# A change to a kernel

A Trainium2 kernel in Tile for eight cores. Each change is traced through the code before it is run; then its result is given, and at the end why.

## The kernel

This version passes the check below. Lines that stand in the diff are not repeated here, as marked.

~~~python
import numpy as np
from concourse import mybir
import concourse.bass as bass
# ... lines 4 to 13 stand in the diff
        "ctx_1024": (("core_a", "core_b"), None, None),
    }
def _constants():
# ... lines 17 to 30 stand in the diff
        onesm[:, q, 16 * q : 16 * q + 16] = 1
        for j in range(4):
# ... lines 33 to 45 stand in the diff
        parts.append(v)
    return np.concatenate(parts, 1).astype(np.float16), off
def kernel(tc, ins, outs):
    nc = tc.nc
    ctab, coff = _constants()
    cdram = nc.inline_tensor(ctab, name="ctab")
# ... lines 52 to 394 stand in the diff
            cc.remote_dma_broadcast_einops(
                every[:], mine[:].rearrange("p t d -> p (t d)"), remote_sem=recv, repeat="R p f -> S p R f"
            )
            cc.wait_inc(recv, 16, acquire=[every[:]])
        od = outs[0][:].rearrange("b (h t p) d -> p (b h) t d", h=2, t=4)
        ev = every[:].rearrange("p r (t d) -> p r t d", t=4)
        for r in range(8):
            eng = nc.sync if r % 2 == 0 else nc.scalar
            eng.dma_start(out=od[:, r], in_=ev[:, r])
~~~

## The check

Each version is built for the chip and then run in the instruction-level simulator with its race detector on. The run must end, and the outputs must be finite and agree with the reference within bounds. A version can fail by a data race, a semaphore race, a deadlock, NaN or inf, wrong values, a read of memory that it has not written, or a refusal by the build. The simulator fills memory that was never written with NaN and refuses most reads of bytes that still belong to an earlier tile. Tile gives a tile its slot at its first write; tiles of one tag take their slots in the order in which the code first writes them, while other ready work may be reordered; a deadlock over slots is found when the kernel is built.

## Change 1, to the kernel above

~~~diff
--- before.py
+++ after.py
@@ -4,10 +4,13 @@
 F16 = mybir.dt.float16
 BF = mybir.dt.bfloat16
 F32 = mybir.dt.float32
+I32 = mybir.dt.int32
 A = mybir.ActivationFunctionType
 OP = mybir.AluOpType
+AX = mybir.AxisListType
 NK = 154
 NR = NK - 128
+H = 256
 def input_shard_spec():
     return {
         "x": (("core_a", "core_b"), "hbm", None),
@@ -17,14 +20,13 @@
     c = {}
     eye = np.eye(128)
     blk = np.kron(np.eye(8), np.ones((16, 16))) / 16.0
+    p = np.arange(128)
     c["ident"] = eye
     c["center"] = eye - blk
+    c["quad"] = (p[:, None] // 32 == np.arange(4)[None, :]).astype(np.float64)
+    c["par"] = ((p[:, None] // 16) % 2 == np.arange(2)[None, :]).astype(np.float64)
+    c["one"] = (p[:, None] % 32 == 16 - 16 * np.arange(2)[None, :]).astype(np.float64)
     c["blk"] = blk
-    p = np.arange(128)
-    quad = (p[:, None] // 32 == np.arange(4)[None, :]).astype(np.float64)
-    par = ((p[:, None] // 16) % 2 == np.arange(2)[None, :]).astype(np.float64)
-    c["quad"] = quad
-    c["par"] = par
     onesm = np.zeros((128, 2, 32))
     onesr = np.zeros((128, 2, 128))
     for q in range(2):
@@ -33,13 +35,7 @@
             onesr[32 * j : 32 * j + NR, q, 32 * j + 16 * q : 32 * j + 16 * q + 16] = 1
     c["onesm"] = onesm.reshape(128, 64)
     c["onesr"] = onesr.reshape(128, 256)
-    sel = np.zeros((128, 8, 128))
-    for e in range(8):
-        sel[e, e, :] = 1
-    c["sel"] = sel.reshape(128, 1024)
-    c["ones"] = np.ones((128, 128))
-    off, parts = {}, []
-    o = 0
+    off, parts, o = {}, [], 0
     for k, v in c.items():
         off[k] = (o, v.shape[1])
         o += v.shape[1]
@@ -52,343 +48,411 @@
     x_d = ins["x"][0]
     ctx_d = ins["ctx_1024"][0]
     g = lambda n: ins["L0_" + n]
-    with tc.sbuf_pool(name="sb", bufs=1) as sb:
+    PE, ACT, DVE, POOL = nc.tensor, nc.scalar, nc.vector, nc.gpsimd
+    with tc.sbuf_pool(name="sb", bufs=1) as sb, tc.psum_pool(name="ps", bufs=1) as ps:
         T = lambda shape, dt, name: sb.tile(shape, dt, name=name)
+        R = lambda shape, dt, name, bufs=2: sb.tile(shape, dt, name=name, tag=name, bufs=bufs)
+        PS = lambda name: ps.tile([128, 2, 512], F32, name=name, tag="s", bufs=2)
+        PM = lambda shape, dt, name: ps.tile(shape, dt, name=name, tag="m", bufs=2)
+        PA = lambda shape, dt, name, tag: ps.tile(shape, dt, name=name, tag=tag, bufs=1)
         cst = T([128, ctab.shape[1]], F16, "cst")
         def C(name, lo=0, hi=None):
             o, w = coff[name]
             return cst[:, o + lo : o + (w if hi is None else hi)]
+        nc.scalar.preload_act_table_set("natural_log_exp_and_others")
         x = T([128, 4, 256], BF, "x")
-        cx = T([128, 2, 256], BF, "cx")
+        cx = T([77, 2, 256], BF, "cx")
         wq = T([128, 2, 256], BF, "wq")
         wk = T([128, 2, 256], BF, "wk")
         wv = T([128, 2, 256], BF, "wv")
         wp = T([128, 2, 256], BF, "wp")
-        nc.sync.dma_start(out=x[:], in_=x_d.rearrange("(t p) d -> p t d", p=128))
-        nc.scalar.dma_start(out=cst[:], in_=cdram[:])
-        nc.sync.dma_start(out=wq[:], in_=g("xattn_Wq")[:].rearrange("(c p) d -> p c d", p=128))
-        nc.sync.dma_start(out=cx[:, 0, :], in_=ctx_d[0:128, :])
-        nc.sync.dma_start(out=cx[:NR, 1, :], in_=ctx_d[128:NK, :])
-        nc.sync.dma_start(out=wk[:], in_=g("xattn_Wk")[:].rearrange("(c p) d -> p c d", p=128))
         gb = T([128, 2], BF, "gb")
+        gr = T([1, 32], BF, "gr")
+        bp = T([128, 256], BF, "bp")
+        wr = T([128, 2, 8], BF, "wr")
+        eb = T([128, 8], BF, "eb")
+        wgu = T([128, 9, 2, 384], BF, "wgu")
+        wd = T([128, 9, 2, 256], BF, "wd")
+        w2 = lambda n: g(n)[:].rearrange("(c p) d -> p c d", p=128)
+        ks = lambda w: w.rearrange("(c p) f -> p c f", p=128)
+        s1 = coff["blk"][0]
+        nc.sync.dma_start(out=wk[:], in_=w2("xattn_Wk"))
+        nc.scalar.dma_start(out=cst[:, :s1], in_=cdram[:, :s1])
+        nc.gpsimd.dma_start(out=cx[:], in_=ctx_d[:, :].rearrange("(p k) d -> p k d", k=2))
+        nc.sync.dma_start(out=wq[:], in_=w2("xattn_Wq"))
+        nc.scalar.dma_start(out=x[:], in_=x_d.rearrange("(t p) d -> p t d", p=128))
+        nc.sync.dma_start(out=cst[:, s1:], in_=cdram[:, s1:])
         with nc.allow_non_contiguous_dma(reason="16 layer-norm scales, one per partition"):
-            for r in range(8):
-                pass
             nc.gpsimd.dma_start(
-                out=gb[:, 0:1],
-                in_=g("xattn_ln_g")[:].unsqueeze(0).unsqueeze(2).broadcast_to([8, 16, 1]),
+                out=gb[:, 0:1], in_=g("xattn_ln_g")[:].unsqueeze(0).unsqueeze(2).broadcast_to([8, 16, 1])
             )
             nc.gpsimd.dma_start(
-                out=gb[:, 1:2],
-                in_=g("xattn_ln_b")[:].unsqueeze(0).unsqueeze(2).broadcast_to([8, 16, 1]),
+                out=gb[:, 1:2], in_=g("xattn_ln_b")[:].unsqueeze(0).unsqueeze(2).broadcast_to([8, 16, 1])
             )
-        nc.sync.dma_start(out=wv[:], in_=g("xattn_Wv")[:].rearrange("(c p) d -> p c d", p=128))
-        nc.sync.dma_start(out=wp[:], in_=g("xattn_Wp")[:].rearrange("(c p) d -> p c d", p=128))
-        bp = T([1, 256], BF, "bp")
-        nc.sync.dma_start(out=bp[:], in_=g("xattn_bp")[:].unsqueeze(0))
-        wr = T([128, 2, 8], BF, "wr")
-        nc.sync.dma_start(out=wr[:], in_=g("ffn_W_gate_router")[:].rearrange("(c p) e -> p c e", p=128))
-        eb = T([128, 8], BF, "eb")
-        nc.gpsimd.dma_start(out=eb[:], in_=g("ffn_expert_bias")[:].partition_broadcast(128))
-        wgu = T([128, 9, 2, 384], BF, "wgu")
-        wd0 = T([128, 9, 256], BF, "wd0")
-        wd1 = T([64, 9, 256], BF, "wd1")
-        ks = lambda w: w.rearrange("(c p) f -> p c f", p=128)
+        nc.sync.dma_start(out=gr[:, 0:16], in_=g("xattn_ln_g")[:].unsqueeze(0))
+        nc.sync.dma_start(out=gr[:, 16:32], in_=g("xattn_ln_b")[:].unsqueeze(0))
+        nc.sync.dma_start(out=wv[:], in_=w2("xattn_Wv"))
+        nc.sync.dma_start(out=wp[:], in_=w2("xattn_Wp"))
+        nc.sync.dma_start(out=bp[:], in_=g("xattn_bp")[:].partition_broadcast(128))
+        nc.sync.dma_start(out=wr[:], in_=ks(g("ffn_W_gate_router")[:]))
+        nc.sync.dma_start(out=eb[:], in_=g("ffn_expert_bias")[:].partition_broadcast(128))
         nc.sync.dma_start(out=wgu[:, 8, :, 0:192], in_=ks(g("ffn_Wg_s")[:]))
         nc.sync.dma_start(out=wgu[:, 8, :, 192:256], in_=ks(g("ffn_Wu_s")[:, 128:192]))
         nc.sync.dma_start(out=wgu[:, 8, :, 256:384], in_=ks(g("ffn_Wu_s")[:, 0:128]))
-        nc.sync.dma_start(out=wd0[:, 8, :], in_=g("ffn_Wd_s")[0:128, :])
-        nc.sync.dma_start(out=wd1[:, 8, :], in_=g("ffn_Wd_s")[128:192, :])
+        nc.sync.dma_start(out=wd[:, 8, 0, :], in_=g("ffn_Wd_s")[0:128, :])
+        nc.sync.dma_start(out=wd[0:64, 8, 1, :], in_=g("ffn_Wd_s")[128:192, :])
         for e in range(8):
             nc.sync.dma_start(out=wgu[:, e, :, 0:192], in_=ks(g("ffn_Wg")[e]))
             nc.sync.dma_start(out=wgu[:, e, :, 192:256], in_=ks(g("ffn_Wu")[e][:, 128:192]))
             nc.sync.dma_start(out=wgu[:, e, :, 256:384], in_=ks(g("ffn_Wu")[e][:, 0:128]))
-        nc.sync.dma_start(out=wd0[:, 0:8, :], in_=g("ffn_Wd")[:, 0:128, :].rearrange("e p d -> p e d"))
-        nc.sync.dma_start(out=wd1[:, 0:8, :], in_=g("ffn_Wd")[:, 128:192, :].rearrange("e p d -> p e d"))
-        gbf = T([128, 2], F32, "gbf")
-        nc.vector.tensor_copy(gbf[:], gb[:])
+        nc.sync.dma_start(out=wd[:, 0:8, 0, :], in_=g("ffn_Wd")[:, 0:128, :].rearrange("e p d -> p e d"))
+        nc.sync.dma_start(out=wd[0:64, 0:8, 1, :], in_=g("ffn_Wd")[:, 128:192, :].rearrange("e p d -> p e d"))
+        warm = T([128, 512], F16, "warm")
+        DVE.memset(warm[:], 0.0)
+        pwarm = PS("pwarm")
+        for i in range(8):
+            PE.matmul(pwarm[:, i % 2, :], warm[:, 0:128], warm[:], start=True, stop=True)
+        eps = T([128, 1], F32, "eps")
+        DVE.memset(eps[:], 1e-5)
+        POOL.memset(wd[64:128, :, 1, :], 0.0)
+        ctxT = T([128, 2, 160], BF, "ctxT")
+        krem = T([128, 2, 2, 4, 32], F16, "krem")
+        vm = T([128, 2, 8, 2, 16], F16, "vm")
+        vr = T([128, 2, 2, 4, 2, 16], F16, "vr")
+        h1s = [T([128, H], F16, f"h1_{i}") for i in range(3)]
+        POOL.memset(ctxT[:], 0.0)
+        POOL.memset(krem[:], 0.0)
+        POOL.memset(vm[:], 0.0)
+        POOL.memset(vr[:], 0.0)
+        for t in h1s:
+            POOL.memset(t[:], 0.0)
+        ident, center, quad = C("ident"), C("center"), C("quad")
+        msk = T([128, 2, 2], F32, "msk_par")
+        DVE.tensor_copy(msk[:, 0, :], C("par"))
+        DVE.tensor_copy(msk[:, 1, :], C("one"))
+        gq = T([128, 2, 2], F32, "gq")
+        bk = T([128, 2], F32, "bk")
+        for i in range(2):
+            DVE.tensor_tensor(gq[:, i, :], msk[:, 0, :], gb[:, i : i + 1].broadcast_to([128, 2]), OP.mult)
+        DVE.tensor_tensor(bk[:], gq[:, 1, :], msk[:, 1, :], OP.add)
         ebf = T([128, 8], F32, "ebf")
-        nc.vector.tensor_copy(ebf[:], eb[:])
-        eps = T([128, 1], F32, "eps")
-        nc.vector.memset(eps[:], 1e-5)
+        DVE.tensor_copy(ebf[:], eb[:])
+        gsq = T([1, 32], F32, "gsq")
+        lim = T([1, 4], F32, "lim")
+        big = T([1, 1], I32, "big")
+        DVE.tensor_tensor(gsq[:], gr[:], gr[:], OP.mult)
+        DVE.tensor_reduce(lim[:, 0:1], gsq[:, 0:16], AX.X, OP.max)
+        DVE.tensor_reduce(lim[:, 1:2], gsq[:, 16:32], AX.X, OP.add)
+        DVE.scalar_tensor_tensor(lim[:, 2:3], lim[:, 0:1], 16.0, lim[:, 1:2], OP.mult, OP.add)
+        DVE.tensor_scalar(lim[:, 3:4], lim[:, 2:3], 75.0, None, OP.is_le)
+        DVE.tensor_scalar(big[:], lim[:, 3:4], -1.0, 1.0, OP.mult, OP.add)
+        def turn(src, mat, name, copy, dt=F16):
+            dst = T([128, 2, 256], dt, name)
+            pt = PM([128, 2, 256], F32, "pt")
+            for cc in range(2):
+                for oc in range(2):
+                    PE.matmul(
+                        pt[:, cc, oc * 128 : oc * 128 + 128], src[:, oc, cc * 128 : cc * 128 + 128], mat,
+                        start=True, stop=True,
+                    )
+            copy(dst[:], pt[:])
+            return dst
+        wkT = turn(wk, center, "wkT", ACT.copy)
+        ptc = PM([128, 2, 2, 77], F32, "ptc")
+        for cc in range(2):
+            for kc in range(2):
+                PE.matmul(
+                    ptc[:, cc, kc, :], cx[:, kc, cc * 128 : cc * 128 + 128], ident[0:77, 0:77], start=True, stop=True
+                )
+        DVE.tensor_copy(ctxT[:, :, 0:NK], ptc[:].rearrange("p c k m -> p c (k m)"))
+        stq = T([128, 2, 6], F32, "stq")
+        mvq = T([128, 2, 2], F32, "mvq")
+        wqc = T([128, 2, 256], F16, "wqc")
+        for oc in range(2):
+            DVE.bn_stats(stq[:, oc, :], wq[:, oc, :])
+            DVE.bn_aggr(mvq[:, oc, :], stq[:, oc, :])
+            DVE.tensor_scalar(wqc[:, oc, :], wq[:, oc, :], mvq[:, oc, 0:1], None, OP.subtract)
+        wqT = turn(wqc, center, "wqT", ACT.copy)
+        xT = T([128, 2, 512], BF, "xT")
+        ptx = PS("ptx")
+        for t in range(4):
+            for cc in range(2):
+                PE.matmul(
+                    ptx[:, cc, t * 128 : t * 128 + 128], x[:, t, cc * 128 : cc * 128 + 128], ident,
+                    start=True, stop=True,
+                )
+        ACT.copy(xT[:, 0, :], ptx[:, 0, :])
+        DVE.tensor_copy(xT[:, 1, :], ptx[:, 1, :])
+        stx = T([128, 4, 6], F32, "stx")
+        mvx = T([128, 4, 2], F32, "mvx")
+        evx = T([128, 4, 1], BF, "evx")
+        for t in range(4):
+            DVE.bn_stats(stx[:, t, :], x[:, t, :])
+            DVE.bn_aggr(mvx[:, t, :], stx[:, t, :])
+        DVE.tensor_scalar(evx[:], mvx[:, :, 1:2], 1e-5, 1e-5, OP.add, OP.mult)
+        pk = PM([128, 2, 160], F32, "pk")
+        for oc in range(2):
+            for cc in range(2):
+                PE.matmul(
+                    pk[:, oc, :], wkT[:, cc, oc * 128 : oc * 128 + 128], ctxT[:, cc, :], start=(cc == 0), stop=(cc == 1)
+                )
+        ksq = T([128, 2, 160], BF, "ksq")
+        ACT.activation(ksq[:], pk[:], A.Square)
+        pkv = PM([128, 2, 160], F32, "pkv")
+        PE.matmul(pkv[:], C("blk"), ksq[:], start=True, stop=True)
+        kl = T([128, 2, 160], F32, "kl")
+        kr = T([128, 2, 160], F32, "kr")
+        ACT.activation(kl[:], pkv[:], A.Ln, bias=eps[:])
+        ACT.activation(kr[:], kl[:], A.Exp, scale=-0.5)
+        kn = T([128, 2, 160], F16, "kn")
+        DVE.tensor_tensor(kn[:], pk[:], kr[:], OP.mult)
+        kp = T([128, 2, 2, 160], F16, "kp")
+        for par in range(2):
+            DVE.tensor_scalar(
+                kp[:, par], kn[:], gq[:, 0, par : par + 1], bk[:, par : par + 1], OP.mult, OP.add
+            )
+        for par in range(2):
+            for c in range(2):
+                POOL.tensor_tensor(
+                    krem[:, par, c, :, 0:NR],
+                    kp[:, par, c, 128:NK].unsqueeze(1).broadcast_to([128, 4, NR]),
+                    quad.unsqueeze(2).broadcast_to([128, 4, NR]),
+                    OP.mult,
+                )
+        qh = [T([128, 2, 2, H], F16, f"qh{h}") for h in range(2)]
+        for h in range(2):
+            pq = PM([128, 2, H], F32, "pq")
+            for oc in range(2):
+                for cc in range(2):
+                    PE.matmul(
+                        pq[:, oc, :], wqT[:, cc, oc * 128 : oc * 128 + 128], xT[:, cc, h * H : h * H + H],
+                        start=(cc == 0), stop=(cc == 1),
+                    )
+            qsq = R([128, 2, H], BF, "qsq")
+            ACT.activation(qsq[:], pq[:], A.Square)
+            pqv = PA([128, 2, H], F32, "pqv", "o" if h == 0 else "sm")
+            PE.matmul(pqv[:], C("blk"), qsq[:], start=True, stop=False, skip_group_check=True)
+            for t in range(2):
+                for c in range(2):
+                    PE.matmul(
+                        pqv[:, c, t * 128 : t * 128 + 128], evx[:, 2 * h + t, :].broadcast_to([128, 128]), ident,
+                        start=False, stop=True, skip_group_check=True,
+                    )
+            ql = R([128, 2, H], F32, "ql")
+            qr = R([128, 2, H], F32, "qr")
+            ACT.activation(ql[:], pqv[:], A.Ln)
+            ACT.activation(qr[:], ql[:], A.Exp, scale=-0.5)
+            qn = R([128, 2, H], F16, "qn")
+            DVE.tensor_tensor(qn[:], pq[:], qr[:], OP.mult)
+            for par in range(2):
+                DVE.tensor_scalar(
+                    qh[h][:, par], qn[:], gq[:, 0, par : par + 1], gq[:, 1, par : par + 1], OP.mult, OP.add
+                )
+        ctxR = T([128, 2, 4, 32], BF, "ctxR")
+        POOL.tensor_copy(ctxR[:], ctxT[:, :, 128:160].unsqueeze(2).broadcast_to([128, 2, 4, 32]))
+        wvT = turn(wv, ident, "wvT", DVE.tensor_copy, BF)
+        pv = PM([128, 256], F32, "pv")
+        pvr = PM([128, 256], F32, "pvr")
+        for cc in range(2):
+            PE.matmul(pv[:], ctxT[:, cc, 0:128], wvT[:, cc, :], start=(cc == 0), stop=(cc == 1))
+        for cc in range(2):
+            PE.matmul(pvr[:], ctxR[:, cc], wvT[:, cc, :], start=(cc == 0), stop=(cc == 1))
+        v4 = pv[:].rearrange("p (cj q d) -> p cj q d", q=2, d=16)
+        vr5 = pvr[:].rearrange("p (c j q d) -> p c j q d", c=2, j=4, q=2)
+        for par in range(2):
+            DVE.tensor_copy(vm[:, par, :, par, :], v4[:, :, par, :])
+            for c in range(2):
+                DVE.tensor_tensor(
+                    vr[:, par, c, :, par, :], vr5[:, c, :, par, :], quad.unsqueeze(2).broadcast_to([128, 4, 16]),
+                    OP.mult,
+                )
+        wpT = turn(wp, ident, "wpT", DVE.tensor_copy, BF)
+        xb = T([128, 4, 256], F32, "xb")
+        POOL.tensor_tensor(xb[:], x[:], bp[:].unsqueeze(1).broadcast_to([128, 4, 256]), OP.add)
+        flag = nc.values_load(
+            big[0:1, 0:1], min_val=0, max_val=1, skip_runtime_bounds_check_because="a comparison's result"
+        )
+        with tc.If(flag > 0):
+            for h in range(2):
+                for t in range(2):
+                    for c in range(2):
+                        for par in range(2):
+                            mneg = R([128, 4, 2, 16], F16, "mneg")
+                            mx = R([128, 4], F32, "mx")
+                            DVE.memset(mneg[:], 0.0)
+                            for jj in range(2):
+                                s = PS("s")
+                                for u in range(2):
+                                    r = slice(64 * jj + 32 * u, 64 * jj + 32 * u + 32)
+                                    PE.matmul(
+                                        s[:, u, 0:NK], qh[h][r, par, c, t * 128 : t * 128 + 128], kp[r, par, c, 0:NK],
+                                        start=True, stop=True,
+                                    )
+                                DVE.tensor_reduce(mx[:, 2 * jj : 2 * jj + 2], s[:, :, 0:NK], AX.X, OP.max)
+                            DVE.tensor_scalar(mneg[:, :, 1 - par, 0], mx[:], -1.0, None, OP.mult)
+                            pm = PM([128, 128], F32, "pm")
+                            PE.matmul(pm[:], mneg[:], ident, start=True, stop=True)
+                            qs = qh[h][:, par, c, t * 128 : t * 128 + 128]
+                            DVE.tensor_tensor(qs, pm[:], qs, OP.add)
         x2 = T([128, 4, 256], F32, "x2")
         hT = T([128, 2, 512], F16, "hT")
-        wts = T([128, 4, 8], F16, "wts")
-        def rstd(out, var, n):
-            tmp = T([128, n], F32, f"ln_{out.name}") if not hasattr(out, "x") else None
-            nc.scalar.activation(tmp[:], var, A.Ln, bias=eps[:])
-            nc.scalar.activation(out, tmp[:], A.Exp, scale=-0.5)
-        def layernorm(src, dst, tag):
-            st = T([128, 4, 6], F32, "st" + tag)
-            mv = T([128, 4, 2], F32, "mv" + tag)
-            lv = T([128, 4, 1], F32, "lv" + tag)
-            rs = T([128, 4, 1], F32, "rs" + tag)
-            for t in range(4):
-                nc.vector.bn_stats(st[:, t, :], src[:, t, :])
-                nc.vector.bn_aggr(mv[:, t, :], st[:, t, :])
-            nc.scalar.activation(lv[:], mv[:, :, 1:2], A.Ln, bias=eps[:])
-            nc.scalar.activation(rs[:], lv[:], A.Exp, scale=-0.5)
-            for t in range(4):
-                nc.vector.tensor_scalar(
-                    dst[:, t, :], src[:, t, :], mv[:, t, 0:1], rs[:, t, :], OP.subtract, OP.mult
-                )
-        with tc.psum_pool(name="ps", bufs=1) as ps:
-            S2 = lambda name: ps.tile([128, 2, 512], F32, name=name, tag="s", bufs=2)
-            P1 = lambda shape, dt, name: ps.tile(shape, dt, name=name, tag="a", bufs=4)
-            ident = C("ident")
-            wqT = T([128, 2, 256], F16, "wqT")
-            wkT = T([128, 2, 256], F16, "wkT")
-            wvT = T([128, 2, 256], F16, "wvT")
-            wpT = T([128, 2, 256], F16, "wpT")
-            for src, dst, mat in ((wq, wqT, "center"), (wk, wkT, "center"), (wv, wvT, "ident"), (wp, wpT, "ident")):
-                pt = P1([128, 2, 256], F32, "pt")
-                for cc in range(2):
-                    for oc in range(2):
-                        nc.tensor.matmul(
-                            pt[:, cc, oc * 128 : oc * 128 + 128],
-                            src[:, oc, cc * 128 : cc * 128 + 128],
-                            C(mat),
-                            start=True,
-                            stop=True,
-                        )
-                nc.scalar.copy(dst[:], pt[:])
-            ctxT = T([128, 2, 160], F16, "ctxT")
-            nc.gpsimd.memset(ctxT[:], 0.0)
-            cxf = T([128, 2, 256], F16, "cxf")
-            nc.gpsimd.memset(cxf[:, 1, :], 0.0)
-            nc.vector.tensor_copy(cxf[:, 0, :], cx[:, 0, :])
-            nc.vector.tensor_copy(cxf[:NR, 1, :], cx[:NR, 1, :])
-            ptc = P1([128, 2, 2, 128], F16, "ptc")
-            for cc in range(2):
-                for kc in range(2):
-                    nc.tensor.transpose(ptc[:, cc, kc, :], cxf[:, kc, cc * 128 : cc * 128 + 128], ident)
-            nc.scalar.copy(ctxT[:, :, 0:128], ptc[:, :, 0, :])
-            nc.scalar.copy(ctxT[:, :, 128:160], ptc[:, :, 1, 0:32])
-            ctxR = T([128, 2, 4, 32], F16, "ctxR")
-            nc.vector.tensor_copy(
-                ctxR[:], ctxT[:, :, 128:160].unsqueeze(2).broadcast_to([128, 2, 4, 32])
-            )
-            pk = P1([128, 2, 160], F32, "pk")
-            for oc in range(2):
-                for cc in range(2):
-                    nc.tensor.matmul(
-                        pk[:, oc, :], wkT[:, cc, oc * 128 : oc * 128 + 128], ctxT[:, cc, :],
-                        start=(cc == 0), stop=(cc == 1),
-                    )
-            ksq = T([128, 2, 160], BF, "ksq")
-            nc.scalar.activation(ksq[:], pk[:], A.Square)
-            pkv = P1([128, 2, 160], F32, "pkv")
-            nc.tensor.matmul(pkv[:], C("blk"), ksq[:], start=True, stop=True)
-            kl = T([128, 2, 160], F32, "kl")
-            kr = T([128, 2, 160], F32, "kr")
-            nc.scalar.activation(kl[:], pkv[:], A.Ln, bias=eps[:])
-            nc.scalar.activation(kr[:], kl[:], A.Exp, scale=-0.5)
-            kn = T([128, 2, 160], F16, "kn")
-            kf = T([128, 2, 160], F16, "kf")
-            nc.vector.tensor_tensor(kn[:], pk[:], kr[:], OP.mult)
-            nc.vector.tensor_scalar(kf[:], kn[:], gbf[:, 0:1], gbf[:, 1:2], OP.mult, OP.add)
-            parf = T([128, 2], F32, "parf")
-            nc.vector.tensor_copy(parf[:], C("par"))
-            kp = T([128, 2, 2, 160], F16, "kp")
-            krem = T([128, 2, 2, 4, 32], F16, "krem")
-            nc.gpsimd.memset(krem[:], 0.0)
-            quad = C("quad")
-            for par in range(2):
-                nc.vector.tensor_scalar(kp[:, par], kf[:], parf[:, par : par + 1], None, OP.mult)
-                for c in range(2):
-                    nc.vector.tensor_tensor(
-                        krem[:, par, c, :, 0:NR],
-                        kp[:, par, c, 128:NK].unsqueeze(1).broadcast_to([128, 4, NR]),
-                        quad.unsqueeze(2).broadcast_to([128, 4, NR]),
-                        OP.mult,
-                    )
-            vm = T([128, 2, 8, 2, 16], F16, "vm")
-            vr = T([128, 2, 2, 4, 2, 16], F16, "vr")
-            nc.gpsimd.memset(vm[:], 0.0)
-            nc.gpsimd.memset(vr[:], 0.0)
-            pv = P1([128, 256], F32, "pv")
-            pvr = P1([128, 256], F32, "pvr")
-            for cc in range(2):
-                nc.tensor.matmul(pv[:], ctxT[:, cc, 0:128], wvT[:, cc, :], start=(cc == 0), stop=(cc == 1))
-            for cc in range(2):
-                nc.tensor.matmul(pvr[:], ctxR[:, cc], wvT[:, cc, :], start=(cc == 0), stop=(cc == 1))
-            v4 = pv[:].rearrange("p (cj q d) -> p cj q d", q=2, d=16)
-            vr5 = pvr[:].rearrange("p (c j q d) -> p c j q d", c=2, j=4, q=2)
-            for par in range(2):
-                nc.vector.tensor_copy(vm[:, par, :, par, :], v4[:, :, par, :])
-                for c in range(2):
-                    nc.vector.tensor_tensor(
-                        vr[:, par, c, :, par, :],
-                        vr5[:, c, :, par, :],
-                        quad.unsqueeze(2).broadcast_to([128, 4, 16]),
-                        OP.mult,
-                    )
-            xn = T([128, 4, 256], F16, "xn")
-            layernorm(x, xn, "1")
-            xnT = T([128, 2, 512], F16, "xnT")
-            ptx = P1([128, 2, 512], F16, "ptx")
-            for t in range(4):
-                for cc in range(2):
-                    nc.tensor.transpose(
-                        ptx[:, cc, t * 128 : t * 128 + 128], xn[:, t, cc * 128 : cc * 128 + 128], ident
-                    )
-            nc.scalar.copy(xnT[:], ptx[:])
-            pq = S2("pq")
-            for oc in range(2):
-                for cc in range(2):
-                    nc.tensor.matmul(
-                        pq[:, oc, :], wqT[:, cc, oc * 128 : oc * 128 + 128], xnT[:, cc, :],
-                        start=(cc == 0), stop=(cc == 1),
-                    )
-            qsq = T([128, 2, 512], BF, "qsq")
-            nc.scalar.activation(qsq[:], pq[:], A.Square)
-            pqv = S2("pqv")
-            for oc in range(2):
-                nc.tensor.matmul(pqv[:, oc, :], C("blk"), qsq[:, oc, :], start=True, stop=True)
-            ql = T([128, 2, 512], F32, "ql")
-            qr = T([128, 2, 512], F32, "qr")
-            nc.scalar.activation(ql[:], pqv[:], A.Ln, bias=eps[:])
-            nc.scalar.activation(qr[:], ql[:], A.Exp, scale=-0.5)
-            qn = T([128, 2, 512], F16, "qn")
-            qf = T([128, 2, 512], F16, "qf")
-            nc.vector.tensor_tensor(qn[:], pq[:], qr[:], OP.mult)
-            nc.vector.tensor_scalar(qf[:], qn[:], gbf[:, 0:1], gbf[:, 1:2], OP.mult, OP.add)
-            acc = [P1([128, 512], F32, f"acc{i}") for i in range(4)]
-            pT = sb.tile([128, 2, 512], BF, name="pT", tag="pT", bufs=4) if False else None
-            oT = T([128, 2, 512], F16, "oT")
-            rsum = T([128, 2, 512], F32, "rsum")
-            def av(dst, w, p, first, last, base):
-                nc.tensor.matmul(dst, w, p, start=first, stop=last, skip_group_check=True)
+        wts = T([128, 4, 8], F32, "wts")
+        def attention(h):
+            o = PA([128, 2, H], F32, "o", "o")
+            sm = PA([128, 2, H], F32, "sm", "sm")
+            first = True
             for c in range(2):
-                for par in range(2):
-                    for jj in range(2):
-                        s = S2("s")
+                for jj in range(2):
+                    s = PS("s")
+                    for par in range(2):
                         for u in range(2):
                             j = 2 * jj + u
                             r = slice(32 * j, 32 * j + 32)
-                            nc.tensor.matmul(
-                                s[:, u, :], kp[r, par, c, 0:128], qf[r, c, :], start=True, stop=True
+                            PE.matmul(
+                                s[:, u, par * H : par * H + H], kp[r, par, c, 0:128], qh[h][r, par, c, :],
+                                start=True, stop=True,
                             )
-                        p = sb.tile([128, 2, 512], BF, name="p", tag="p", bufs=4)
-                        nc.scalar.activation(p[:], s[:], A.Exp, scale=0.5)
-                        for u in range(2):
-                            j = 2 * jj + u
-                            r = slice(32 * j, 32 * j + 32)
-                            nc.tensor.matmul(
-                                acc[c][r, :], vm[:, par, 4 * c + j], p[:, u, :],
-                                start=(par == 0), stop=False, skip_group_check=True,
-                                tile_position=(0, 32 * j),
-                            )
-                            nc.tensor.matmul(
-                                acc[2 + c][r, :], C("onesm", 32 * par, 32 * par + 32), p[:, u, :],
-                                start=(par == 0), stop=False, skip_group_check=True,
-                                tile_position=(0, 32 * j),
-                            )
-                s = S2("s")
+                    p = R([128, 2, 512], BF, "p", 6)
+                    ACT.activation(p[:], s[:], A.Exp, scale=0.5)
+                    for dst, w in ((o, None), (sm, "onesm")):
+                        for par in range(2):
+                            for u in range(2):
+                                j = 2 * jj + u
+                                r = slice(32 * j, 32 * j + 32)
+                                lw = vm[:, par, 4 * c + j] if w is None else C("onesm", 32 * par, 32 * par + 32)
+                                PE.matmul(
+                                    dst[r, c, :], lw, p[:, u, par * H : par * H + H],
+                                    start=(c == 0 and par == 0), stop=False, skip_group_check=True,
+                                    tile_position=(0, 32 * j),
+                                )
+            s = PS("s")
+            for c in range(2):
                 for par in range(2):
-                    nc.tensor.matmul(
-                        s[:, par, :], krem[:, par, c], qf[:, c, :], start=True, stop=True
-                    )
-                p = sb.tile([128, 2, 512], BF, name="p", tag="p", bufs=4)
-                nc.scalar.activation(p[:], s[:], A.Exp, scale=0.5)
-                for par in range(2):
-                    nc.tensor.matmul(
-                        acc[c][:], vr[:, par, c], p[:, par, :], start=False, stop=(par == 1), skip_group_check=True
-                    )
-                    nc.tensor.matmul(
-                        acc[2 + c][:], C("onesr", 128 * par, 128 * par + 128), p[:, par, :],
-                        start=False, stop=(par == 1), skip_group_check=True,
-                    )
-                nc.vector.reciprocal(rsum[:, c, :], acc[2 + c][:])
-                nc.vector.tensor_tensor(oT[:, c, :], acc[c][:], rsum[:, c, :], OP.mult)
-            py = S2("py")
-            for t in range(4):
-                yo = py[:, t // 2, (t % 2) * 256 : (t % 2) * 256 + 256]
-                nc.tensor.matmul(yo, cst[0:1, coff["ones"][0] : coff["ones"][0] + 128], bp[:],
-                                 start=(t % 2 == 0), stop=False, skip_group_check=True)
+                    PE.matmul(
+                        s[:, c, par * H : par * H + H], krem[:, par, c], qh[h][:, par, c, :], start=True, stop=True
+                    )
+            p = R([128, 2, 512], BF, "p", 6)
+            ACT.activation(p[:], s[:], A.Exp, scale=0.5)
+            for dst, w in ((sm, "onesr"), (o, None)):
                 for c in range(2):
-                    nc.tensor.matmul(yo, oT[:, c, t * 128 : t * 128 + 128], wpT[:, c, :], start=False, stop=(c == 1),
-                                     skip_group_check=True)
-                nc.vector.tensor_tensor(x2[:, t, :], yo, x[:, t, :], OP.add)
-            h = T([128, 4, 256], F16, "h")
-            layernorm(x2, h, "2")
-            pth = P1([128, 2, 512], F16, "pth")
-            for t in range(4):
+                    for par in range(2):
+                        lw = vr[:, par, c] if w is None else C("onesr", 128 * par, 128 * par + 128)
+                        PE.matmul(
+                            dst[:, c, :], lw, p[:, c, par * H : par * H + H], start=False, stop=(c == 1 and par == 1),
+                            skip_group_check=True,
+                        )
+            return o, sm
+        def chain(h, o, sm):
+            rs = R([128, 2, H], F32, "rs")
+            oT = R([128, 2, H], F16, "oT")
+            for c in range(2):
+                DVE.reciprocal(rs[:, c, :], sm[:, c, :])
+                DVE.tensor_tensor(oT[:, c, :], o[:, c, :], rs[:, c, :], OP.mult)
+            py = PM([128, 2, 256], F32, "py")
+            st = R([128, 2, 6], F32, "st")
+            mv = R([128, 2, 2], F32, "mv")
+            rstd = R([128, 2, 1], F32, "rstd")
+            hh = R([128, 2, 256], F16, "hh")
+            for t in range(2):
+                for c in range(2):
+                    PE.matmul(
+                        py[:, t, :], oT[:, c, t * 128 : t * 128 + 128], wpT[:, c, :],
+                        start=(t == 0 and c == 0), stop=(c == 1), skip_group_check=True,
+                    )
+                xt = x2[:, 2 * h + t, :]
+                DVE.tensor_tensor(xt, py[:, t, :], xb[:, 2 * h + t, :], OP.add)
+                DVE.bn_stats(st[:, t, :], xt)
+                DVE.bn_aggr(mv[:, t, :], st[:, t, :])
+                POOL.tensor_scalar(rstd[:, t, :], mv[:, t, 1:2], 1e-5, -0.5, OP.add, OP.pow)
+                DVE.tensor_scalar(hh[:, t, :], xt, mv[:, t, 0:1], rstd[:, t, :], OP.subtract, OP.mult)
+            pth = PM([128, 2, H], F16, "pth")
+            for t in range(2):
                 for cc in range(2):
-                    nc.tensor.transpose(
-                        pth[:, cc, t * 128 : t * 128 + 128], h[:, t, cc * 128 : cc * 128 + 128], ident
-                    )
-            nc.scalar.copy(hT[:], pth[:])
-            pr = P1([128, 4, 8], F32, "pr")
-            for t in range(4):
+                    PE.transpose(pth[:, cc, t * 128 : t * 128 + 128], hh[:, t, cc * 128 : cc * 128 + 128], ident)
+            DVE.tensor_copy(hT[:, :, h * H : h * H + H], pth[:])
+            pr = PM([128, 2, 8], F32, "pr")
+            for t in range(2):
                 for cc in range(2):
-                    nc.tensor.matmul(
-                        pr[:, t, :], hT[:, cc, t * 128 : t * 128 + 128], wr[:, cc, :],
+                    PE.matmul(
+                        pr[:, t, :], hT[:, cc, h * H + t * 128 : h * H + t * 128 + 128], wr[:, cc, :],
                         start=(t == 0 and cc == 0), stop=(cc == 1), skip_group_check=True,
                     )
-            z = T([128, 4, 8], F32, "z")
-            ez = T([128, 4, 8], F32, "ez")
-            sc = T([128, 4, 8], F32, "sc")
-            bs = T([128, 4, 8], F32, "bs")
-            top = T([128, 4, 8], F32, "top")
-            nc.vector.tensor_scalar(z[:], pr[:], -1.0, 80.0, OP.mult, OP.min)
-            nc.scalar.activation(ez[:], z[:], A.Exp)
-            nc.vector.tensor_scalar_add(ez[:], ez[:], 1.0)
-            nc.vector.reciprocal(sc[:], ez[:])
-            nc.vector.tensor_tensor(bs[:], sc[:], ebf[:].unsqueeze(1).broadcast_to([128, 4, 8]), OP.add)
-            for t in range(4):
-                nc.vector.max(top[:, t, :], bs[:, t, :])
-            msk = T([128, 4, 8], F32, "msk")
-            wsum = T([128, 4, 1], F32, "wsum")
-            nc.vector.tensor_tensor(msk[:], bs[:], top[:, :, 1:2].broadcast_to([128, 4, 8]), OP.is_ge)
-            nc.vector.tensor_tensor(msk[:], msk[:], sc[:], OP.mult)
-            nc.vector.tensor_reduce(wsum[:], msk[:], mybir.AxisListType.X, OP.add)
-            nc.vector.tensor_scalar_add(wsum[:], wsum[:], 1e-20)
-            nc.vector.reciprocal(wsum[:], wsum[:])
-            nc.vector.tensor_tensor(wts[:], msk[:], wsum[:].broadcast_to([128, 4, 8]), OP.mult)
-            pw = P1([8, 4, 128], F16, "pw")
-            for t in range(4):
-                nc.tensor.transpose(pw[:, t, :], wts[:, t, :], ident)
-            wT = T([8, 512], F16, "wT")
-            nc.scalar.copy(wT[:], pw[:])
-        with tc.psum_pool(name="ps2", bufs=1) as ps:
-            po = ps.tile([128, 2, 512], F32, name="po")
+            z = R([128, 2, 8], F32, "z")
+            ez = R([128, 2, 8], F32, "ez")
+            sc = R([128, 2, 8], F32, "sc")
+            bs = R([128, 2, 8], F32, "bs")
+            top = R([128, 2, 8], F32, "top")
+            mk = R([128, 2, 8], F32, "mk")
+            ws = R([128, 2, 1], F32, "ws")
+            if h == 0:
+                DVE.tensor_scalar(z[:], pr[:], -1.0, 80.0, OP.mult, OP.min)
+                ACT.activation(ez[:], z[:], A.Exp)
+                DVE.tensor_scalar_add(ez[:], ez[:], 1.0)
+                DVE.reciprocal(sc[:], ez[:])
+            else:
+                DVE.tensor_scalar(z[:], pr[:], 1e-6, -80.0, OP.add, OP.max)
+                ACT.activation(sc[:], z[:], A.Silu)
+                DVE.reciprocal(ez[:], z[:])
+                DVE.tensor_tensor(sc[:], sc[:], ez[:], OP.mult)
+            DVE.tensor_tensor(bs[:], sc[:], ebf[:].unsqueeze(1).broadcast_to([128, 2, 8]), OP.add)
+            for t in range(2):
+                DVE.max(top[:, t, :], bs[:, t, :])
+            DVE.tensor_tensor(mk[:], bs[:], top[:, :, 1:2].broadcast_to([128, 2, 8]), OP.is_ge)
+            DVE.tensor_tensor(mk[:], mk[:], sc[:], OP.mult)
+            DVE.tensor_reduce(ws[:], mk[:], AX.X, OP.add)
+            DVE.tensor_scalar_add(ws[:], ws[:], 1e-20)
+            DVE.reciprocal(ws[:], ws[:])
+            DVE.tensor_tensor(
+                wts[:, 2 * h : 2 * h + 2, :], mk[:], ws[:].broadcast_to([128, 2, 8]), OP.mult
+            )
+        mine = T([128, 4, 256], BF, "mine")
+        nh = [0]
+        def gate_up(h, e):
+            gu = PS("gu")
+            for m in range(3):
+                for cc in range(2):
+                    PE.matmul(
+                        gu[:, m // 2, (m % 2) * H : (m % 2) * H + H], wgu[:, e, cc, m * 128 : m * 128 + 128],
+                        hT[:, cc, h * H : h * H + H], start=(cc == 0), stop=(cc == 1), skip_group_check=True,
+                    )
+            sg = R([128, 512], F16, "sg", 3)
+            h0 = R([128, H], F16, "h0", 3)
+            h1 = h1s[nh[0] % 3]
+            nh[0] += 1
+            ACT.activation(sg[:], gu[:, 0, :], A.Silu)
+            DVE.tensor_tensor(h0[:], gu[:, 1, 0:H], sg[:, 0:H], OP.mult)
+            DVE.tensor_tensor(h1[0:64, :], gu[64:128, 0, H : 2 * H], sg[0:64, H : 2 * H], OP.mult)
+            return h0, h1
+        def down(h, e, h0, h1, last):
+            pd = PM([128, 2, 256], F32, "pd")
+            for t in range(2):
+                tt = slice(t * 128, t * 128 + 128)
+                PE.matmul(pd[:, t, :], h0[:, tt], wd[:, e, 0, :], start=True, stop=False, skip_group_check=True)
+                PE.matmul(pd[:, t, :], h1[:, tt], wd[:, e, 1, :], start=False, stop=True, skip_group_check=True)
+            for t in range(2):
+                xt = x2[:, 2 * h + t, :]
+                if e == 8:
+                    DVE.tensor_tensor(xt, pd[:, t, :], xt, OP.add)
+                else:
+                    DVE.scalar_tensor_tensor(
+                        mine[:, 2 * h + t, :] if last else xt, pd[:, t, :], wts[:, 2 * h + t, e : e + 1], xt,
+                        OP.mult, OP.add,
+                    )
+        def moe(h):
             order = [8, 0, 1, 2, 3, 4, 5, 6, 7]
-            for i, e in enumerate(order):
-                G = lambda name: ps.tile([128, 512], F32, name=name, tag="g", bufs=6)
-                pa, pb, pc = G("pa"), G("pb"), G("pc")
-                for m, dst in enumerate((pa, pb, pc)):
-                    for cc in range(2):
-                        nc.tensor.matmul(
-                            dst[:], wgu[:, e, cc, m * 128 : m * 128 + 128], hT[:, cc, :],
-                            start=(cc == 0), stop=(cc == 1),
-                        )
-                B = lambda shape, name: sb.tile(shape, F16, name=name, tag=name, bufs=2)
-                sg0, sg1 = B([128, 512], "sg0"), B([64, 512], "sg1")
-                h0, h1 = B([128, 512], "h0"), B([64, 512], "h1")
-                nc.scalar.activation(sg0[:], pa[:], A.Silu)
-                nc.scalar.activation(sg1[:], pb[0:64, :], A.Silu)
-                if e < 8:
-                    pwb = G("pwb")
-                    nc.tensor.matmul(pwb[:], cst[0:8, coff["sel"][0] + e * 128 : coff["sel"][0] + e * 128 + 128], wT[:],
-                                     start=True, stop=True)
-                    wb = B([128, 512], "wb")
-                    nc.scalar.copy(wb[:], pwb[:])
-                    nc.vector.tensor_tensor(sg0[:], sg0[:], wb[:], OP.mult)
-                    nc.vector.tensor_tensor(sg1[:], sg1[:], wb[0:64, :], OP.mult)
-                nc.vector.tensor_tensor(h0[:], pc[:], sg0[:], OP.mult)
-                nc.vector.tensor_tensor(h1[:], pb[64:128, :], sg1[:], OP.mult)
-                for t in range(4):
-                    oo = po[:, t // 2, (t % 2) * 256 : (t % 2) * 256 + 256]
-                    tt = slice(t * 128, t * 128 + 128)
-                    nc.tensor.matmul(oo, h0[:, tt], wd0[:, e, :], start=(i == 0 and t % 2 == 0), stop=False,
-                                     skip_group_check=True)
-                    nc.tensor.matmul(oo, h1[:, tt], wd1[:, e, :], start=False, stop=(i == 8), skip_group_check=True)
-            mine = T([128, 4, 256], BF, "mine")
-            for t in range(4):
-                nc.vector.tensor_tensor(
-                    mine[:, t, :], po[:, t // 2, (t % 2) * 256 : (t % 2) * 256 + 256], x2[:, t, :], OP.add
-                )
+            prev = None
+            for e in order:
+                cur = (e, *gate_up(h, e))
+                if prev:
+                    down(h, *prev, False)
+                prev = cur
+            down(h, *prev, True)
+        oa = attention(0)
+        chain(0, *oa)
+        ob = attention(1)
+        chain(1, *ob)
+        moe(0)
+        moe(1)
         every = T([128, 8, 1024], BF, "every")
         with tc.collective(replica_groups=[list(range(8))], shared_outs=[every[:]], sems=1) as cc:
             (recv,) = cc.sems
~~~

### Trace

1. Hunks in order.
   - Header: adds I32, AX, H=256.
   - Constants: adds `one`, reorders, drops `sel` and `ones`; widths 128+128+4+2+2+128+64+256.
   - Body, loads: one PSUM pool with tags s, m (2 each) and o, sm (1 each); new gr, `bp` on 128 partitions, and merged `wd`; `cst` loaded in two parts; `cx` as [77,2,256].
   - Body, K and Q: centred Wq instead of a normalised x; a ones row in kp; q per parity and half.
   - Body, rest: a flag with `tc.If`; attention, chain and moe per token half; `wts` becomes F32 and scales after the down matmul.
   - The collective tail is unchanged.

2. PSUM space. `PS` is [128,2,512] F32, two banks, times 2 = 4. `PM` is at most 512 F32, one bank, times 2 = 2. Tags o and sm take one each. The total is 8 of 8, and no second pool is open. SBUF holds about 13.8 KB of wgu, 9.2 KB of wd and small tiles, far from the limit.

3. Does a constant read cross the split? `s1 = coff["blk"][0]` = 264. The columns of ident, center, quad, par and one lie below 264 and are written by the scalar-queue load. blk, onesm and onesr (264 to 711) come from the sync load. Each reader's bytes are written by one of them.

4. Are the context keys consistent after the new layout? Partition p of `cx` holds rows 2p and 2p+1. `ptc[:, cc, kc, m]` is row 2m+kc, so column kc*77+m of `ctxT`; 2*77 = 154 = NK. Columns 154 to 159 keep the memset zero. K, V and `ctxR` all read this order, and a permutation of keys cancels in softmax. The matmul operands both have 77 partitions.

5. Is LayerNorm of x still right? `wqc` subtracts each row's mean over inputs, which equals subtracting x's mean. The missing rstd must enter the head variance: q/sqrt(var_q + eps*(var_x+eps)). `evx` is (var+1e-5)*1e-5, and its broadcast column against ident gives evx[n] on every output row, for token n. So `ql = Ln(pqv)` rightly has no bias.

6. Does that addition accumulate? `pqv[:]` is written with start=True over all 512 columns, setting every bit; the four 128-column pieces use start=False and add. By the Trainium skill's PSUM page a matmul without the first flag adds where the bit is set. The group check is skipped on all five.

7. What does the ones row do? For par=0, `one` is at p%32==16, inside the opposite parity, where `gq` is zero. So kp=1 and qh=0 there, product 0. In the flag block `mneg[:, :, 1 - par, 0]` is feature 32j+16*(1-par), the same row, so -max is added to each score. With the flag at 0, scores are as before. krem copies the row through quad, so remainder keys get the same shift.

8. The flag. lim[3] is 1 when 16*max g² + sum b² is at most 75; `big` is 1 minus it. Every lim column is written before it is read. (4|g|+|b|)² halved is at most the bound, so unshifted exp stays at or below e^75, finite in BF16 and F32. Inside the block each s, pm, mx and mneg is written before it is read; the two u matmuls from different row tiles go to different banks.

9. Attention score banks. For c=0, jj=0: par 0 and 1, u=0 write bank 0 from row tile 0; u=1 writes bank 1 from row tile 1. Two row tiles never share one of these banks. The second start=True in a bank clears bits but not data, and nothing accumulates there. All 1024 columns are written before Exp. The remainder tile fills [c, par*H] likewise.

10. o and sm bits, with c=0 and c=1 sharing one bank. In quadrant j the start is only at c=0, par=0; it clears the whole bank for that quadrant. c=0, par=1 adds. At c=1, par=0 the columns 256 to 511 have clear bits, so it overwrites; par=1 adds. Last, vr and onesr add over all four quadrants, already set. This closes; the masks in onesr (26 rows per block) drop padded keys whose exp is 1.

11. Slots. Can tag m cycle? Order: pt, ptc, pt, pk, pkv, pq, pq, pt, pv, pvr, pt, then py, pth, pr, pd. pk and pkv live together, two slots; pq needs only pqv from o or sm. pqv for h=0 uses o, h=1 uses sm, both freed by qn before `attention(0)`. `attention(1)` needs o from `chain(0)`, which needs only m slots. Each s is freed by its Exp or Silu. There is no cycle. p has 6 slots and five are made per half.

12. Chain. py starts only at t=0,c=0; t=1 finds clear bits and overwrites. DVE reads t=0 while PE may write t=1 in the same bank; the framework serialises same-bank pairs of two engines within one tensor. `POOL.tensor_scalar` has SBUF operands only; (var+1e-5)^-0.5 is positive. The Trainium skill does not say whether that engine takes pow.

13. Router. h=0 is 1/(1+exp(-z)); h=1 is silu(z)/z, which is the sigmoid. Could z be exactly zero? The 1e-6 shift makes that require one particular logit. The sum of the top-two scores normalises into F32 `wts`, legal as a per-partition scalar.

14. Expert halves. m=0 is Wg[0:128], m=1 is Wg[128:192] over Wu[128:192], m=2 is Wu[0:128]. h1[0:64] takes PSUM rows 64 to 127 and SBUF rows 0 to 63: one SBUF input, so no quadrant hazard.

15. K=128 in `down`: who writes rows 64 to 127? `wd[64:128, :, 1, :]` and all three h1s are memset to zero, and later writes touch only rows 0 to 63. Each t of pd starts at h0 and adds h1. e=8 first adds the shared expert; e=7, last, writes `mine` for its two token tiles. Halves 0 and 1 cover all four.

16. Load types. eb and gr moved to or appear on the sync queue, which cannot cast; every other weight, xattn_bp included, already loads to BF there. The input dtypes are left out, but nothing printed points to a different one.

17. Forecast. No fault is found. The riskiest access is the shared o/sm bank, closed by `start=(c == 0 and par == 0)` with c outermost. Remaining doubt lies in the conditional block and in pow on its engine. A pass is expected.

Verdict before the run: it passes the check (chance of passing: 77 in 100).

### Result

The version was refused by the build.

~~~text
AssertionError: tensor_scalar on nc.gpsimd: op0=add and op1=pow must each be one of bypass, add, subtract, mult, max, min, is_equal, is_gt, is_ge, is_le, is_lt, the Pool engine's TENSOR_SCALAR op set (neuron-cc: NCC_IXCG966 "Instruction engine check failed (Pool)"; a bit-vector op pair is a Vector-engine-only form there, NCC_IBIR766). not_equal and the bit-vector ops run on nc.vector.tensor_scalar; divide, pow, mod and abs_max on neither engine's tensor_scalar
~~~

## Trying a fix

The message rejects a Pool `tensor_scalar` whose pair is op0=add and op1=pow: `add` is in the listed set, `pow` is not, and it adds that `pow` runs on neither engine's `tensor_scalar`. Only `POOL.tensor_scalar(rstd[:, t, :], mv[:, t, 1:2], 1e-5, -0.5, OP.add, OP.pow)` in `chain` has this pair, and change 1 introduced it; step 12 left the question open. A repair has to supply (var+1e-5)^-0.5 before `hh` uses `rstd` as its scalar, and moving the line to `DVE` would meet the same refusal. ScalarE can give it as exp(-0.5*ln(var+1e-5)), with `eps` as the bias, as the lines for `kl` and `kr` do. No other printed line uses `OP.pow`.

~~~diff
--- before.py
+++ after.py
@@ -364,5 +364,6 @@
                 DVE.bn_stats(st[:, t, :], xt)
                 DVE.bn_aggr(mv[:, t, :], st[:, t, :])
-                POOL.tensor_scalar(rstd[:, t, :], mv[:, t, 1:2], 1e-5, -0.5, OP.add, OP.pow)
+                ACT.activation(rstd[:, t, :], mv[:, t, 1:2], A.Ln, bias=eps[:])
+                ACT.activation(rstd[:, t, :], rstd[:, t, :], A.Exp, scale=-0.5)
                 DVE.tensor_scalar(hh[:, t, :], xt, mv[:, t, 0:1], rstd[:, t, :], OP.subtract, OP.mult)
             pth = PM([128, 2, H], F16, "pth")
~~~

Both functions already serve the K path with the same bias tile, and `eps` holds 1e-5 on all 128 partitions. The in-place Exp reads what Ln wrote, a dependency that the framework orders. No tile or PSUM slot is added, so the space totals stand. The remaining risk is a fault that the refusal hid, most likely in the conditional block or in an operand form not built so far. A pass is the likelier outcome. Chance of passing: 77 in 100.

The patched version passed the check.

The run confirms that the refused instruction was the fault and that no second one lay behind it for the check; the patched version was not run on a chip. The patch cures the fault for the check. It gives up keeping this step off ScalarE, and `chain(1)`, whose router branch uses `A.Silu`, now runs `A.Ln` and `A.Exp` as well. One Ln and one Exp over `mv[:, :, 1:2]` between two loops over `t` would also do.

## Why change 1 failed

The deciding rule is that each engine's `tensor_scalar` accepts a fixed set of ops, and both ops of a pair must be in it. It is a rule of the build and comes from the message. Before the change, `layernorm` formed the same kind of reciprocal root on ScalarE, through `lv` into `rs`, so no `tensor_scalar` had to raise to a power. The other Pool arithmetic uses `tensor_tensor` with mult or add.

On a chip. The build refuses this version, so no program exists and nothing reaches a chip.

The trace in hindsight. Step 12 went wrong. It reached the very instruction, checked that its operands lie in SBUF and that the base is positive, left open whether the engine takes pow, and moved on. Step 17 repeated the doubt and still forecast a pass. An unanswered legality question was given too little weight.

The printed diff gave a hint: the removed `layernorm` formed the same quantity with `A.Ln` and `A.Exp` on ScalarE, and `OP.pow` occurs nowhere else in change 1's diff. That made a new op on a new engine the riskiest point, rather than the shared o/sm bank named in step 17. The op list itself is not printed in the kernel, so it had to be known.

Smaller slips, which did not decide the run, are in step 11. It lists the m-tag order without `pm`, which the flag block also takes from that tag. It says that each s is freed by its Exp or Silu, but `gu` is also read by the DVE multiplies into `h0` and `h1`, the flag block's `s` by `DVE.tensor_reduce`, and `ptx` by its copies into `xT`. It also has `pqv` freed by qn, but the last reader of `pqv` is the Ln into `ql`. Step 2 counts the rest of SBUF as small tiles, but `every` alone takes 16 KB per partition, more than `wgu`; the total is still far from the limit. The patched version's pass agrees that none of these hid a fault.

To carry over. When a change writes a tensor_scalar or moves one to another engine, check each of op0 and op1 against that instruction's op set on that engine; pow is in neither engine's tensor_scalar set.
